# A change to a kernel

A Trainium2 kernel in Tile for eight cores. Each change is traced through the code before it is run; then its result is given, and at the end why.

## The inputs

From the reference program:

~~~python
kernel_name = 'mk_xattn_ffn_d1_seqx_r8_fcc498'
~~~

The reference program's inputs, by name, type and shape, before any split over the cores:

~~~text
x: bfloat16 [16, 128, 256]
ctx_512: bfloat16 [16, 128, 64]
L0_ffn_wg_router: bfloat16 [32, 256]
L0_ffn_w_gate: bfloat16 [32, 256, 176]
L0_ffn_w_up: bfloat16 [32, 256, 176]
L0_ffn_w_down: bfloat16 [32, 176, 256]
L0_ffn_ws_gate: bfloat16 [256, 352]
L0_ffn_ws_up: bfloat16 [256, 352]
L0_ffn_ws_down: bfloat16 [352, 256]
~~~

## The kernel

This version passes the check below.

~~~python
import numpy as np
import ml_dtypes
import concourse.bass as bass
import concourse.tile as tile
from concourse import mybir
from concourse.libnrt import get_dma_mask_from_physical, logical_to_physical_core_id, PhysicalAddress
_N_CORES = 8
BF = mybir.dt.bfloat16
F32 = mybir.dt.float32
ALU = mybir.AluOpType
ACTF = mybir.ActivationFunctionType
AX = mybir.AxisListType
NE = 32
CAP = 768.0
IF_ENG = [mybir.EngineType.PE, mybir.EngineType.DVE, mybir.EngineType.Activation]
def input_shard_spec() -> dict[str, tuple]:
    return {
        "x": (("core_a", "core_b", "hbm"), None, None),
        "ctx_512": (("core_a", "core_b", "hbm"), None, None),
    }
def _const_table():
    p = np.arange(128)
    ident = np.eye(128)
    tri = (p[:, None] < p[None, :]).astype(np.float64)
    sel = np.zeros((128, 4, 128))
    for r in range(4):
        for q in range(128):
            sel[8 * r + q // 16, r, q] = 1.0
    cols = [ident, tri, sel.reshape(128, 512)]
    return np.concatenate(cols, axis=1).astype(ml_dtypes.bfloat16)
def _lt_table():
    t = np.zeros((8, 8, 128))
    for pid in range(8):
        t[pid, :pid, :] = 1.0
    return t.reshape(8, 1024).astype(ml_dtypes.bfloat16)
def kernel(tc: tile.TileContext, ins: dict, outs: list) -> None:
    nc = tc.nc
    out = outs[0]
    x, ctx = ins["x"], ins["ctx_512"]
    wr = ins["L0_ffn_wg_router"]
    wg, wu, wd = ins["L0_ffn_w_gate"], ins["L0_ffn_w_up"], ins["L0_ffn_w_down"]
    sg, su, sd = ins["L0_ffn_ws_gate"], ins["L0_ffn_ws_up"], ins["L0_ffn_ws_down"]
    ctab = nc.inline_tensor(_const_table(), name="ctab")
    ltab = nc.inline_tensor(_lt_table(), name="ltab")
    wt_dram = [nc.dram_tensor(f"wt_dram{b}", [NE, 128], BF) for b in range(2)]
    with (
        tc.sbuf_pool(name="const", bufs=1) as cp,
        tc.sbuf_pool(name="wts", bufs=1) as wp,
        tc.sbuf_pool(name="act", bufs=1) as ap,
        tc.sbuf_pool(name="rot", bufs=4) as rp,
        tc.psum_pool(name="ps", bufs=1) as pp,
    ):
        def order(insts):
            for prev, nxt in zip(insts, insts[1:]):
                tc.add_manual_dep(nxt.ins, prev.ins.name, mybir.DependencyInfo(
                    mybir.DependencyClass.NoSync, mybir.DependencyReason.DATA))
        def pa(shape, dt=F32):
            return pp.tile(shape, dt, tag="a", bufs=3, name="psa")
        def pm(shape, dt=F32):
            return pp.tile(shape, dt, tag="m", bufs=2, name="psm")
        qp = [ap.tile([128, 2, 4, 4, 32], BF, name=f"qp{b}") for b in range(2)]
        kp = ap.tile([128, 4, 4, 32], BF, name="kp")
        ones = cp.tile([128, 128], BF, name="ones")
        recv = [ap.tile([128, 7, 256], BF, name=f"recv{b}") for b in range(2)]
        mhalf = cp.tile([128, 2], F32, name="mhalf")
        vaug = ap.tile([128, 2, 8, 9], BF, name="vaug")
        warm = cp.tile([1, 1], F32, name="warm")
        nc.gpsimd.memset(mhalf[:], -0.5)
        nc.gpsimd.memset(kp[:], 0.0)
        nc.gpsimd.memset(vaug[:, :, :, 8:9], 1.0)
        nc.gpsimd.memset(kp[:, :, :, 8:9], 1.0)
        nc.vector.memset(warm[:], 0.0)
        nc.vector.memset(ones[:], 1.0)
        nc.vector.memset(qp[0][:], 0.0)
        nc.vector.memset(qp[1][:], 0.0)
        xs = ap.tile([128, 2, 256], BF, name="xs")
        nc.sync.dma_start(out=xs[:], in_=x[:, :, :].rearrange("b s e -> s b e"))
        cs = ap.tile([128, 2, 64], BF, name="cs")
        nc.scalar.dma_start(out=cs[:], in_=ctx[:, :, :].rearrange("b s e -> s b e"))
        ca = cp.tile([128, 128], BF, name="ca")
        nc.scalar.dma_start(out=ca[:], in_=ctab[:, 0:128])
        nc.scalar.activation(warm[:], warm[:], ACTF.Exp)
        cb = cp.tile([128, 640], BF, name="cb")
        ident = ca[:, 0:128]
        tri = cb[:, 0:128]
        sel = cb[:, 128:640]
        wrs = cp.tile([NE, 256], BF, name="wrs")
        lt = cp.tile([1, 8, 128], BF, name="lt")
        pid = nc.sync.partition_id()
        wgt, wut = [], []
        for c in range(4):
            g_t = wp.tile([128, 8, 2, 176], BF, name=f"wg{c}")
            u_t = wp.tile([128, 8, 2, 176], BF, name=f"wu{c}")
            for h in range(2):
                lo = 8 * c + 4 * h
                for t_, w_ in ((g_t, wg), (u_t, wu)):
                    nc.sync.dma_start(
                        out=t_[:, 4 * h:4 * h + 4, :, :],
                        in_=w_[lo:lo + 4, :, :].rearrange("e (p k) f -> p e k f", k=2),
                    )
            wgt.append(g_t)
            wut.append(u_t)
            if c == 0:
                nc.sync.dma_start(out=cb[:], in_=ctab[:, 128:768])
                nc.sync.dma_start(out=wrs[:], in_=wr[:, :])
                nc.sync.dma_start(out=lt[:], in_=ltab[bass.ds(pid, 1), :].rearrange("o (r t) -> o r t", r=8))
        rgt = [wp.tile([128, 2, 3, 8, 16], BF, name=f"rg{c}") for c in range(4)]
        rut = [wp.tile([128, 2, 3, 8, 16], BF, name=f"ru{c}") for c in range(4)]
        sgt = wp.tile([128, 2, 384], BF, name="sgt")
        sut = wp.tile([128, 2, 384], BF, name="sut")
        sdt = wp.tile([128, 3, 256], BF, name="sdt")
        nc.sync.dma_start(out=sgt[:, :, 0:352], in_=sg[:, :].rearrange("(p k) f -> p k f", k=2))
        nc.sync.dma_start(out=sut[:, :, 0:352], in_=su[:, :].rearrange("(p k) f -> p k f", k=2))
        nc.sync.dma_start(out=sdt[:, 0:2, :], in_=sd[0:256, :].rearrange("(k p) d -> p k d", p=128))
        nc.sync.dma_start(out=sdt[0:96, 2, :], in_=sd[256:352, :])
        wdf = wp.tile([128, NE, 256], BF, name="wdf")
        wdr = wp.tile([128, 12, 256], BF, name="wdr")
        for c in range(4):
            nc.sync.dma_start(
                out=wdf[:, 8 * c:8 * c + 8, :],
                in_=wd[8 * c:8 * c + 8, 0:128, :].rearrange("e p d -> p e d"),
            )
        for e in range(NE):
            r, pc = divmod(e, 8)
            nc.sync.dma_start(
                out=wdr[16 * pc:16 * pc + 16, 3 * r:3 * r + 3, :],
                in_=wd[e, 128:176, :].rearrange("(j q) d -> q j d", j=3),
            )
        def layernorm_stats(src, tag):
            st = rp.tile([128, 6], F32, name="st", tag=f"st{tag}", bufs=2)
            nc.vector.bn_stats(st[:], src)
            mv = rp.tile([128, 2], F32, name="mv", tag=f"mv{tag}", bufs=2)
            nc.vector.bn_aggr(mv[:], st[:])
            ve = rp.tile([128, 1], F32, name="ve", tag=f"ve{tag}", bufs=2)
            nc.vector.tensor_scalar(ve[:], mv[:, 1:2], 1e-5, None, op0=ALU.add)
            rs = rp.tile([128, 1], F32, name="rs", tag=f"rs{tag}", bufs=2)
            pw = nc.gpsimd.tensor_tensor(rs[:], ve[:], mhalf[:, 0:1], ALU.pow)
            return mv, rs, pw
        ln1 = [layernorm_stats(xs[:, b, :], "q") for b in range(2)]
        pool_seq = [ln1[0][2], ln1[1][2]]
        nc.scalar.copy(kp[:, :, :, 0:8], cs[:].rearrange("p b (j k d) -> p (b j) k d", j=2, k=4))
        nc.scalar.copy(vaug[:, :, :, 0:8], cs[:].rearrange("p b (k d) -> p b k d", k=8))
        sq = rp.tile([128, 16, 8], F32, name="sq", bufs=1)
        cv = cs[:].rearrange("p b (k d) -> p (b k) d", d=8)
        nc.vector.tensor_tensor(sq[:], cv, cv, ALU.mult)
        kn = rp.tile([128, 16], F32, name="kn", bufs=1)
        nc.vector.reduce_sum(kn[:], sq[:], axis=AX.X)
        kb = rp.tile([128, 16], BF, name="kb", bufs=1)
        nc.vector.tensor_scalar(kb[:], kn[:], 110.0, None, op0=ALU.is_gt)
        kps = pm([128, 4, 128], BF)
        for i in range(4):
            nc.tensor.transpose(kps[:, i, :], kp[:, i].rearrange("p k d -> p (k d)"), ident)
        kT = ap.tile([128, 4, 128], BF, name="kT")
        nc.scalar.copy(kT[:], kps[:])
        fps = pm([1, 16])
        nc.tensor.matmul(fps[:], lhsT=ones[:, 0:1], rhs=kb[:], start=True, stop=True)
        flag = ap.tile([1, 1], mybir.dt.int32, name="flag")
        nc.vector.tensor_reduce(flag[:], fps[:], axis=AX.X, op=ALU.max)
        qT = [[ap.tile([128, 4, 128], BF, name=f"qT{b}{j}") for j in range(2)] for b in range(2)]
        def q_transposes(b):
            for j in range(2):
                qps = pm([128, 4, 128], BF)
                for g in range(4):
                    nc.tensor.transpose(qps[:, g, :], qp[b][:, j, g].rearrange("p k d -> p (k d)"), ident)
                if j == 0:
                    nc.vector.tensor_copy(qT[b][j][:], qps[:])
                else:
                    nc.scalar.copy(qT[b][j][:], qps[:])
        for b in range(2):
            for j in range(2):
                nc.vector.tensor_scalar(
                    qp[b][:, j, :, :, 0:8],
                    xs[:, b, 128 * j:128 * j + 128].rearrange("p (k g d) -> p g k d", k=4, g=4),
                    ln1[b][0][:, 0:1], ln1[b][1][:], op0=ALU.subtract, op1=ALU.mult)
            q_transposes(b)
        for b in range(2):
            nc.vector.memset(recv[b][:], 0.0)
        unsafe = nc.values_load(flag[0:1, 0:1], engines=IF_ENG, min_val=0, max_val=1)
        with tc.If(unsafe > 0):
            for b in range(2):
                for j in range(2):
                    mxs = rp.tile([128, 4, 4], F32, name="mxs", bufs=2)
                    for h in range(2):
                        S = pa([128, 2, 4, 128])
                        for k2 in range(2):
                            k = 2 * h + k2
                            for g in range(4):
                                nc.tensor.matmul(
                                    S[:, k2, g, :], lhsT=qT[b][j][32 * k:32 * k + 8, g, :],
                                    rhs=kT[32 * k:32 * k + 8, 2 * b + j, :], start=True, stop=True)
                        nc.vector.tensor_reduce(mxs[:, 2 * h:2 * h + 2, :], S[:], axis=AX.X, op=ALU.max)
                    nc.vector.tensor_scalar(
                        qp[b][:, j, :, :, 8], mxs[:].rearrange("p k g -> p g k"), -1.0, None, op0=ALU.mult)
                q_transposes(b)
        x1, xnT, los, ln2 = [], [], [], []
        for b in range(2):
            o = pm([128, 32, 9])
            for j in range(2):
                for h in range(2):
                    t_ = pa([128, 2, 512])
                    for k2 in range(2):
                        k = 2 * h + k2
                        nc.tensor.matmul(
                            t_[:, k2, :], lhsT=kT[32 * k:32 * k + 9, 2 * b + j, :],
                            rhs=qT[b][j][32 * k:32 * k + 9].rearrange("p g s -> p (g s)"), start=True, stop=True)
                    p_ = rp.tile([128, 8, 128], BF, name="p", tag="P", bufs=4)
                    last_exp = nc.scalar.activation(
                        p_[:].rearrange("p g s -> p (g s)"), t_[:].rearrange("p k s -> p (k s)"), ACTF.Exp,
                        scale=float(1.0 / np.sqrt(8.0)))
                    for i in range(8):
                        kk = 4 * j + 2 * h + i // 4
                        nc.tensor.matmul(o[:, 4 * kk + i % 4, :], lhsT=p_[:, i, :], rhs=vaug[:, b, kk, :], start=True, stop=True)
            rc = rp.tile([128, 32, 1], F32, name="rc", bufs=2)
            nc.vector.reciprocal(rc[:], o[:, :, 8:9])
            at = rp.tile([128, 32, 8], F32, name="at", bufs=2)
            nc.vector.tensor_tensor(at[:], o[:, :, 0:8], rc[:].to_broadcast([128, 32, 8]), ALU.mult)
            x1_ = ap.tile([128, 256], F32, name=f"x1_{b}")
            nc.vector.tensor_tensor(x1_[:], at[:].rearrange("p h d -> p (h d)"), xs[:, b, :], ALU.add)
            mv2, rs2, pw2 = layernorm_stats(x1_[:], "h")
            h_ = ap.tile([128, 256], BF, name=f"hi{b}")
            nc.vector.tensor_scalar(h_[:], x1_[:], mv2[:, 0:1], rs2[:], op0=ALU.subtract, op1=ALU.mult)
            hps = pm([128, 2, 128], BF)
            for k in range(2):
                nc.tensor.transpose(hps[:, k, :], h_[:, k::2], ident)
            hT = ap.tile([128, 2, 128], BF, name=f"hT{b}")
            nc.vector.tensor_copy(hT[:], hps[:])
            xf = rp.tile([128, 256], F32, name="xf", bufs=2)
            xi = nc.gpsimd.tensor_scalar(xf[:], x1_[:], mv2[:, 0:1], rs2[:], op0=ALU.subtract, op1=ALU.mult)
            lo_ = rp.tile([128, 256], BF, name="lo", bufs=2)
            li = nc.gpsimd.tensor_tensor(lo_[:], xf[:], h_[:], ALU.subtract)
            x1.append(x1_)
            xnT.append(hT)
            los.append(lo_)
            ln2.append([pw2, xi, li])
        def pack(c):
            for k in range(2):
                for d_, w_ in ((rgt[c], wgt[c]), (rut[c], wut[c])):
                    packs[c].append(nc.gpsimd.tensor_copy(d_[:, k], w_[:, :, k, 128:176].rearrange("p e (j q) -> p j e q", j=3)))
        packs = [[], [], [], []]
        for c in range(4):
            pack(c)
        order(pool_seq + packs[0] + ln2[0] + packs[1] + ln2[1] + packs[2] + packs[3])
        for t_ in (sgt, sut):
            nc.gpsimd.memset(t_[:, :, 352:384], 0.0)
        nc.gpsimd.memset(sdt[96:128, 2, :], 0.0)
        wrT = cp.tile([128, 2, NE], BF, name="wrT")
        wps = pm([128, 2, NE], BF)
        for k in range(2):
            nc.tensor.transpose(wps[:, k, :], wrs[:, k::2], ident[0:NE, 0:NE])
        nc.vector.tensor_copy(wrT[:], wps[:])
        masks, wgts = [], []
        NEG = -3.0e38
        def route(b):
            lps = pm([128, 2, 128], BF)
            for k in range(2):
                nc.tensor.transpose(lps[:, k, :], los[b][:, k::2], ident)
            loT = rp.tile([128, 2, 128], BF, name="loT", bufs=2)
            nc.vector.tensor_copy(loT[:], lps[:])
            lg = pm([128, NE])
            for i, src in enumerate((xnT[b], loT)):
                for k in range(2):
                    nc.tensor.matmul(lg[:], lhsT=src[:, k, :], rhs=wrT[:, k, :], start=(i + k == 0), stop=(i + k == 2))
            lc = rp.tile([128, NE + 2], F32, name="lc", bufs=2)
            nc.vector.memset(lc[:, NE:NE + 2], NEG)
            nc.vector.tensor_copy(lc[:, 0:NE], lg[:])
            m8 = rp.tile([128, 8], F32, name="m8", bufs=2)
            nc.vector.max(m8[:], lc[:, 0:NE])
            nc.vector.memset(m8[:, 6:8], NEG)
            er = rp.tile([128, NE + 2], F32, name="er", bufs=2)
            nc.vector.match_replace(er[:], m8[:], lc[:], -3.3e38)
            mk = ap.tile([128, NE], BF, name=f"mk{b}")
            nc.vector.tensor_scalar(mk[:], er[:, 0:NE], -3.2e38, None, op0=ALU.is_lt)
            masks.append(mk)
            z = rp.tile([128, NE], F32, name="z", bufs=2)
            nc.vector.tensor_scalar(z[:], lc[:, 0:NE], m8[:, 0:1], -1.0, op0=ALU.subtract, op1=ALU.add)
            sz = rp.tile([128, NE], F32, name="sz", bufs=2)
            si = nc.scalar.activation(sz[:], z[:], ACTF.Silu)
            order([last_exp, si])
            dz = rp.tile([128, NE], F32, name="dz", bufs=2)
            nc.vector.tensor_tensor(dz[:], z[:], sz[:], ALU.subtract)
            nc.vector.reciprocal(dz[:], dz[:])
            ee = rp.tile([128, NE], F32, name="ee", bufs=2)
            nc.vector.tensor_tensor(ee[:], sz[:], dz[:], ALU.mult)
            es = rp.tile([128, NE], F32, name="es", bufs=2)
            nc.vector.tensor_tensor(es[:], ee[:], mk[:], ALU.mult)
            zz = rp.tile([128, 2], F32, name="zz", bufs=2)
            nc.vector.reduce_sum(zz[:, 0:1], ee[:], axis=AX.X)
            nc.vector.reduce_sum(zz[:, 1:2], es[:], axis=AX.X)
            den = rp.tile([128, 1], F32, name="den", bufs=2)
            nc.vector.scalar_tensor_tensor(den[:], zz[:, 0:1], 1e-20, zz[:, 1:2], op0=ALU.mult, op1=ALU.add)
            rd = rp.tile([128, 1], F32, name="rd", bufs=2)
            nc.vector.reciprocal(rd[:], den[:])
            wt = ap.tile([128, NE], F32, name=f"wt{b}")
            nc.vector.tensor_scalar(wt[:], es[:], rd[:], None, op0=ALU.mult)
            wgts.append(wt)
        for b in range(2):
            route(b)
        cps = pm([2, NE])
        for b in range(2):
            nc.tensor.matmul(cps[:], lhsT=ones[:, 0:2], rhs=masks[b][:], start=(b == 0), stop=(b == 1))
        cnt = ap.tile([2, NE], BF, name="cnt")
        nc.vector.tensor_copy(cnt[:], cps[:])
        allc = ap.tile([2, 8, NE], BF, name="allc")
        with tc.collective(replica_groups=[list(range(8))], shared_outs=[allc[:]], sems=1) as cc:
            inc = cc.remote_dma_broadcast_einops(allc[:], cnt[:], remote_sem=cc.sems[0], repeat="R p f -> S p R f")
            cc.wait_inc(cc.sems[0], inc, acquire=[allc[:]])
        tall = [ap.tile([128, 44, 128], BF, name=f"tall{b}") for b in range(2)]
        shh = [ap.tile([128, 3, 128], BF, name=f"shh{b}") for b in range(2)]
        def glu(b, n, gw, uw, dst):
            gu = pa([128, 2, 4, 128])
            g_, u_ = gu[:, 0], gu[:, 1]
            for i in range(n):
                for k in range(2):
                    nc.tensor.matmul(g_[:, i, :], lhsT=gw(i, k), rhs=xnT[b][:, k, :], start=(k == 0), stop=(k == 1))
            for i in range(n):
                for k in range(2):
                    nc.tensor.matmul(u_[:, i, :], lhsT=uw(i, k), rhs=xnT[b][:, k, :], start=(k == 0), stop=(k == 1))
            s_ = rp.tile([128, 4, 128], BF, name="s", tag="silu", bufs=4)
            si = nc.scalar.activation(s_[:, 0:n, :], g_[:, 0:n, :], ACTF.Silu)
            order([last_exp, si])
            return nc.vector.tensor_tensor(dst, s_[:, 0:n, :], u_[:, 0:n, :], ALU.mult)
        def gate_up(b):
            for c in range(4):
                for h in range(2):
                    glu(b, 4,
                        lambda i, k: wgt[c][:, 4 * h + i, k, 0:128],
                        lambda i, k: wut[c][:, 4 * h + i, k, 0:128],
                        tall[b][:, 11 * c + 4 * h:11 * c + 4 * h + 4, :])
                glu(b, 3,
                    lambda i, k: rgt[c][:, k, i].rearrange("p e q -> p (e q)"),
                    lambda i, k: rut[c][:, k, i].rearrange("p e q -> p (e q)"),
                    tall[b][:, 11 * c + 8:11 * c + 11, :])
            return glu(b, 3,
                lambda i, k: sgt[:, k, 128 * i:128 * i + 128],
                lambda i, k: sut[:, k, 128 * i:128 * i + 128],
                shh[b][:, :, :])
        gate_up(0)
        wbc, wrm = [], []
        for b in range(2):
            pos = pm([128, NE])
            nc.tensor.matmul(pos[:], lhsT=tri, rhs=masks[b][:], start=True, stop=False)
            if b == 1:
                nc.tensor.matmul(pos[:], lhsT=ones, rhs=masks[0][:], start=False, stop=False)
            for r in range(8):
                nc.tensor.matmul(pos[:], lhsT=lt[0:1, r, :], rhs=allc[0:1, r, :], start=False, stop=(r == 7))
            wm = rp.tile([128, NE], BF, name="wm", bufs=2)
            nc.vector.scalar_tensor_tensor(wm[:], pos[:], CAP - 0.5, wgts[b][:], op0=ALU.is_lt, op1=ALU.mult)
            wtp = pm([NE, 128], BF)
            nc.tensor.transpose(wtp[:], wm[:], ident)
            wT = rp.tile([NE, 128], BF, name="wT", bufs=2)
            nc.vector.tensor_copy(wT[:], wtp[:])
            nc.scalar.dma_start(out=wt_dram[b][:, :], in_=wT[:])
            rps = pm([128, 4, 128])
            for r in range(4):
                nc.tensor.matmul(rps[:, r, :], lhsT=sel[0:NE, 128 * r:128 * r + 128], rhs=wT[:], start=True, stop=True)
            wr_ = ap.tile([128, 4, 128], BF, name=f"wrm{b}")
            nc.scalar.copy(wr_[:], rps[:])
            wb_ = ap.tile([128, NE, 128], BF, name=f"wbc{b}")
            nc.scalar.dma_start(
                out=wb_[:].rearrange("p e t -> p (e t)"),
                in_=wt_dram[b][:, :].rearrange("e t -> (e t)").unsqueeze(0).to_broadcast([128, NE * 128]),
            )
            wbc.append(wb_)
            wrm.append(wr_)
        last_glu = gate_up(1)
        def down(b):
            y = pm([128, 256])
            for i in range(3):
                nc.tensor.matmul(y[:], lhsT=shh[b][:, i, :], rhs=sdt[:, i, :], start=(i == 0), stop=False)
            for c in range(4):
                t0 = 11 * c
                hh = rp.tile([128, 11, 128], BF, name="hh", bufs=3)
                h0 = nc.vector.tensor_tensor(hh[:, 0:8, :], tall[b][:, t0:t0 + 8, :], wbc[b][:, 8 * c:8 * c + 8, :], ALU.mult)
                h1 = nc.vector.tensor_tensor(
                    hh[:, 8:11, :], tall[b][:, t0 + 8:t0 + 11, :],
                    wrm[b][:, c:c + 1, :].to_broadcast([128, 3, 128]), ALU.mult)
                order([last_glu, h0])
                order([last_glu, h1])
                for i in range(11):
                    rhs = wdf[:, 8 * c + i, :] if i < 8 else wdr[:, 3 * c + i - 8, :]
                    nc.tensor.matmul(y[:], lhsT=hh[:, i, :], rhs=rhs, start=False, stop=(c == 3 and i == 10))
            f_ = ap.tile([128, 256], BF, name=f"fin{b}")
            nc.vector.tensor_tensor(f_[:], y[:], x1[b][:], ALU.add)
            return f_
        N_ENG = 16
        with tc.collective(replica_groups=[list(range(8))], shared_outs=[recv[0][:], recv[1][:]], sems=2) as oc:
            fins = []
            for b in range(2):
                f_ = down(b)
                fins.append(f_)
                nc.sync.dma_start(out=out[b, :, :], in_=f_[:])
                for arm in tc.SwitchCoreId([mybir.EngineType.Pool], n=128):
                    rank = arm.logical % 8
                    root_log = arm.logical - rank
                    if rank != 0:
                        dst = PhysicalAddress.from_phys(logical_to_physical_core_id(root_log))
                        mask = get_dma_mask_from_physical(arm.pa.phys, dst.phys)
                        oc.remote_dma(recv[b][:, rank - 1, :], f_[:], remote_sem=oc.sems[b],
                                      pid=dst.pnc, routing_id=dst.rid, dma_engine_mask=mask)
                    else:
                        oc.wait_entry_barrier(synchronizes=[recv[b][:]])
                        tot = sum(
                            get_dma_mask_from_physical(logical_to_physical_core_id(root_log + r), arm.pa.phys).bit_count()
                            for r in range(1, 8))
                        oc.wait_inc(oc.sems[b], tot, acquire=[recv[b][:]])
                nc.sync.dma_start(
                    out=out[2:16, :, :].rearrange("(r q) s d -> s r q d", q=2)[:, :, b, :],
                    in_=recv[b][:],
                )
~~~

## The check

Each version is built for the chip and then run in the instruction-level simulator with its race detector on. The run must end, and the outputs must be finite and agree with the reference within bounds. A version can fail by a data race, a semaphore race, a deadlock, NaN or inf, wrong values, a read of memory that it has not written, or a refusal by the build. The simulator fills memory that was never written with NaN and refuses most reads of bytes that still belong to an earlier tile. Tile gives a tile its slot at its first write; tiles of one tag take their slots in the order in which the code first writes them, while other ready work may be reordered; a deadlock over slots is found when the kernel is built.

## Change 1, to the kernel above

~~~diff
--- before.py
+++ after.py
@@ -12,6 +12,7 @@
 AX = mybir.AxisListType
 NE = 32
 CAP = 768.0
+N_WARM = 24
 IF_ENG = [mybir.EngineType.PE, mybir.EngineType.DVE, mybir.EngineType.Activation]
 def input_shard_spec() -> dict[str, tuple]:
     return {
@@ -62,9 +63,9 @@
         kp = ap.tile([128, 4, 4, 32], BF, name="kp")
         ones = cp.tile([128, 128], BF, name="ones")
         recv = [ap.tile([128, 7, 256], BF, name=f"recv{b}") for b in range(2)]
-        mhalf = cp.tile([128, 2], F32, name="mhalf")
         vaug = ap.tile([128, 2, 8, 9], BF, name="vaug")
         warm = cp.tile([1, 1], F32, name="warm")
+        mhalf = cp.tile([128, 1], F32, name="mhalf")
         nc.gpsimd.memset(mhalf[:], -0.5)
         nc.gpsimd.memset(kp[:], 0.0)
         nc.gpsimd.memset(vaug[:, :, :, 8:9], 1.0)
@@ -126,17 +127,21 @@
                 out=wdr[16 * pc:16 * pc + 16, 3 * r:3 * r + 3, :],
                 in_=wd[e, 128:176, :].rearrange("(j q) d -> q j d", j=3),
             )
-        def layernorm_stats(src, tag):
-            st = rp.tile([128, 6], F32, name="st", tag=f"st{tag}", bufs=2)
-            nc.vector.bn_stats(st[:], src)
+        def bn(st, i, src):
+            return nc.vector.bn_stats(st[:, i, :], src)
+        def layernorm_stats(st, tag):
             mv = rp.tile([128, 2], F32, name="mv", tag=f"mv{tag}", bufs=2)
-            nc.vector.bn_aggr(mv[:], st[:])
+            ag = nc.vector.bn_aggr(mv[:], st[:])
+            rs = rp.tile([128, 1], F32, name="rs", tag=f"rs{tag}", bufs=2)
             ve = rp.tile([128, 1], F32, name="ve", tag=f"ve{tag}", bufs=2)
-            nc.vector.tensor_scalar(ve[:], mv[:, 1:2], 1e-5, None, op0=ALU.add)
-            rs = rp.tile([128, 1], F32, name="rs", tag=f"rs{tag}", bufs=2)
-            pw = nc.gpsimd.tensor_tensor(rs[:], ve[:], mhalf[:, 0:1], ALU.pow)
-            return mv, rs, pw
-        ln1 = [layernorm_stats(xs[:, b, :], "q") for b in range(2)]
+            ag = nc.vector.tensor_scalar(ve[:], mv[:, 1:2], 1e-5, None, op0=ALU.add)
+            pw = nc.gpsimd.tensor_tensor(rs[:], ve[:], mhalf[:], ALU.pow)
+            return mv, rs, pw, ag
+        ln1 = []
+        for b in range(2):
+            st = rp.tile([128, 1, 6], F32, name="st", tag="stq", bufs=2)
+            bn(st, 0, xs[:, b, :])
+            ln1.append(layernorm_stats(st, "q"))
         pool_seq = [ln1[0][2], ln1[1][2]]
         nc.scalar.copy(kp[:, :, :, 0:8], cs[:].rearrange("p b (j k d) -> p (b j) k d", j=2, k=4))
         nc.scalar.copy(vaug[:, :, :, 0:8], cs[:].rearrange("p b (k d) -> p b k d", k=8))
@@ -163,18 +168,18 @@
                 for g in range(4):
                     nc.tensor.transpose(qps[:, g, :], qp[b][:, j, g].rearrange("p k d -> p (k d)"), ident)
                 if j == 0:
-                    nc.vector.tensor_copy(qT[b][j][:], qps[:])
+                    i_ = nc.vector.tensor_copy(qT[b][j][:], qps[:])
                 else:
                     nc.scalar.copy(qT[b][j][:], qps[:])
+            return i_
         for b in range(2):
             for j in range(2):
                 nc.vector.tensor_scalar(
                     qp[b][:, j, :, :, 0:8],
                     xs[:, b, 128 * j:128 * j + 128].rearrange("p (k g d) -> p g k d", k=4, g=4),
                     ln1[b][0][:, 0:1], ln1[b][1][:], op0=ALU.subtract, op1=ALU.mult)
-            q_transposes(b)
-        for b in range(2):
-            nc.vector.memset(recv[b][:], 0.0)
+            q_last = q_transposes(b)
+        order([q_last] + [nc.vector.memset(recv[b][:], 0.0) for b in range(2)])
         unsafe = nc.values_load(flag[0:1, 0:1], engines=IF_ENG, min_val=0, max_val=1)
         with tc.If(unsafe > 0):
             for b in range(2):
@@ -192,10 +197,13 @@
                     nc.vector.tensor_scalar(
                         qp[b][:, j, :, :, 8], mxs[:].rearrange("p k g -> p g k"), -1.0, None, op0=ALU.mult)
                 q_transposes(b)
-        x1, xnT, los, ln2 = [], [], [], []
+        x1, xnT, los, ln2, dvs = [], [], [], [], []
         for b in range(2):
-            o = pm([128, 32, 9])
+            x1_ = ap.tile([128, 256], F32, name=f"x1_{b}")
+            st = rp.tile([128, 2, 6], F32, name="st", tag="sth", bufs=2)
+            dv = []
             for j in range(2):
+                o = pm([128, 16, 9])
                 for h in range(2):
                     t_ = pa([128, 2, 512])
                     for k2 in range(2):
@@ -209,21 +217,26 @@
                         scale=float(1.0 / np.sqrt(8.0)))
                     for i in range(8):
                         kk = 4 * j + 2 * h + i // 4
-                        nc.tensor.matmul(o[:, 4 * kk + i % 4, :], lhsT=p_[:, i, :], rhs=vaug[:, b, kk, :], start=True, stop=True)
-            rc = rp.tile([128, 32, 1], F32, name="rc", bufs=2)
-            nc.vector.reciprocal(rc[:], o[:, :, 8:9])
-            at = rp.tile([128, 32, 8], F32, name="at", bufs=2)
-            nc.vector.tensor_tensor(at[:], o[:, :, 0:8], rc[:].to_broadcast([128, 32, 8]), ALU.mult)
-            x1_ = ap.tile([128, 256], F32, name=f"x1_{b}")
-            nc.vector.tensor_tensor(x1_[:], at[:].rearrange("p h d -> p (h d)"), xs[:, b, :], ALU.add)
-            mv2, rs2, pw2 = layernorm_stats(x1_[:], "h")
+                        nc.tensor.matmul(o[:, 8 * h + i, :], lhsT=p_[:, i, :], rhs=vaug[:, b, kk, :], start=True, stop=True)
+                rc = rp.tile([128, 16, 1], F32, name="rc", bufs=2)
+                cols = slice(128 * j, 128 * j + 128)
+                dv.append(nc.vector.reciprocal(rc[:], o[:, :, 8:9]))
+                at = rp.tile([128, 16, 8], F32, name="at", bufs=2)
+                dv.append(nc.vector.tensor_tensor(at[:], o[:, :, 0:8], rc[:].to_broadcast([128, 16, 8]), ALU.mult))
+                dv.append(nc.vector.tensor_tensor(
+                    x1_[:, cols], at[:].rearrange("p h d -> p (h d)"), xs[:, b, cols], ALU.add))
+                dv.append(bn(st, j, x1_[:, cols]))
+            mv2, rs2, pw2, ag = layernorm_stats(st, "h")
+            dv.append(ag)
             h_ = ap.tile([128, 256], BF, name=f"hi{b}")
-            nc.vector.tensor_scalar(h_[:], x1_[:], mv2[:, 0:1], rs2[:], op0=ALU.subtract, op1=ALU.mult)
-            hps = pm([128, 2, 128], BF)
+            hi_i = nc.vector.tensor_scalar(h_[:], x1_[:], mv2[:, 0:1], rs2[:], op0=ALU.subtract, op1=ALU.mult)
+            hps = pm([128, 8, 128], BF)
+            for i in range(N_WARM if b == 0 else 0):
+                nc.tensor.transpose(hps[:, 2 + i % 6, :], ident, ident)
             for k in range(2):
                 nc.tensor.transpose(hps[:, k, :], h_[:, k::2], ident)
             hT = ap.tile([128, 2, 128], BF, name=f"hT{b}")
-            nc.vector.tensor_copy(hT[:], hps[:])
+            ht_i = nc.vector.tensor_copy(hT[:], hps[:, 0:2, :])
             xf = rp.tile([128, 256], F32, name="xf", bufs=2)
             xi = nc.gpsimd.tensor_scalar(xf[:], x1_[:], mv2[:, 0:1], rs2[:], op0=ALU.subtract, op1=ALU.mult)
             lo_ = rp.tile([128, 256], BF, name="lo", bufs=2)
@@ -232,6 +245,7 @@
             xnT.append(hT)
             los.append(lo_)
             ln2.append([pw2, xi, li])
+            dvs.append((dv, hi_i, ht_i))
         def pack(c):
             for k in range(2):
                 for d_, w_ in ((rgt[c], wgt[c]), (rut[c], wut[c])):
@@ -247,59 +261,60 @@
         wps = pm([128, 2, NE], BF)
         for k in range(2):
             nc.tensor.transpose(wps[:, k, :], wrs[:, k::2], ident[0:NE, 0:NE])
-        nc.vector.tensor_copy(wrT[:], wps[:])
+        wrt_i = nc.vector.tensor_copy(wrT[:], wps[:])
         masks, wgts = [], []
         NEG = -3.0e38
         def route(b):
+            seq = []
             lps = pm([128, 2, 128], BF)
             for k in range(2):
                 nc.tensor.transpose(lps[:, k, :], los[b][:, k::2], ident)
             loT = rp.tile([128, 2, 128], BF, name="loT", bufs=2)
-            nc.vector.tensor_copy(loT[:], lps[:])
+            seq.append(nc.vector.tensor_copy(loT[:], lps[:]))
             lg = pm([128, NE])
             for i, src in enumerate((xnT[b], loT)):
                 for k in range(2):
                     nc.tensor.matmul(lg[:], lhsT=src[:, k, :], rhs=wrT[:, k, :], start=(i + k == 0), stop=(i + k == 2))
             lc = rp.tile([128, NE + 2], F32, name="lc", bufs=2)
             nc.vector.memset(lc[:, NE:NE + 2], NEG)
-            nc.vector.tensor_copy(lc[:, 0:NE], lg[:])
+            seq.append(nc.vector.tensor_copy(lc[:, 0:NE], lg[:]))
             m8 = rp.tile([128, 8], F32, name="m8", bufs=2)
-            nc.vector.max(m8[:], lc[:, 0:NE])
-            nc.vector.memset(m8[:, 6:8], NEG)
+            seq.append(nc.vector.max(m8[:], lc[:, 0:NE]))
+            seq.append(nc.vector.memset(m8[:, 6:8], NEG))
             er = rp.tile([128, NE + 2], F32, name="er", bufs=2)
-            nc.vector.match_replace(er[:], m8[:], lc[:], -3.3e38)
+            seq.append(nc.vector.match_replace(er[:], m8[:], lc[:], -3.3e38))
             mk = ap.tile([128, NE], BF, name=f"mk{b}")
-            nc.vector.tensor_scalar(mk[:], er[:, 0:NE], -3.2e38, None, op0=ALU.is_lt)
+            seq.append(nc.vector.tensor_scalar(mk[:], er[:, 0:NE], -3.2e38, None, op0=ALU.is_lt))
             masks.append(mk)
             z = rp.tile([128, NE], F32, name="z", bufs=2)
-            nc.vector.tensor_scalar(z[:], lc[:, 0:NE], m8[:, 0:1], -1.0, op0=ALU.subtract, op1=ALU.add)
+            seq.append(nc.vector.tensor_scalar(z[:], lc[:, 0:NE], m8[:, 0:1], -1.0, op0=ALU.subtract, op1=ALU.add))
             sz = rp.tile([128, NE], F32, name="sz", bufs=2)
             si = nc.scalar.activation(sz[:], z[:], ACTF.Silu)
             order([last_exp, si])
             dz = rp.tile([128, NE], F32, name="dz", bufs=2)
-            nc.vector.tensor_tensor(dz[:], z[:], sz[:], ALU.subtract)
-            nc.vector.reciprocal(dz[:], dz[:])
+            seq.append(nc.vector.tensor_tensor(dz[:], z[:], sz[:], ALU.subtract))
+            seq.append(nc.vector.reciprocal(dz[:], dz[:]))
             ee = rp.tile([128, NE], F32, name="ee", bufs=2)
-            nc.vector.tensor_tensor(ee[:], sz[:], dz[:], ALU.mult)
+            seq.append(nc.vector.tensor_tensor(ee[:], sz[:], dz[:], ALU.mult))
             es = rp.tile([128, NE], F32, name="es", bufs=2)
-            nc.vector.tensor_tensor(es[:], ee[:], mk[:], ALU.mult)
+            seq.append(nc.vector.tensor_tensor(es[:], ee[:], mk[:], ALU.mult))
             zz = rp.tile([128, 2], F32, name="zz", bufs=2)
-            nc.vector.reduce_sum(zz[:, 0:1], ee[:], axis=AX.X)
-            nc.vector.reduce_sum(zz[:, 1:2], es[:], axis=AX.X)
+            seq.append(nc.vector.reduce_sum(zz[:, 0:1], ee[:], axis=AX.X))
+            seq.append(nc.vector.reduce_sum(zz[:, 1:2], es[:], axis=AX.X))
             den = rp.tile([128, 1], F32, name="den", bufs=2)
-            nc.vector.scalar_tensor_tensor(den[:], zz[:, 0:1], 1e-20, zz[:, 1:2], op0=ALU.mult, op1=ALU.add)
+            seq.append(nc.vector.scalar_tensor_tensor(den[:], zz[:, 0:1], 1e-20, zz[:, 1:2], op0=ALU.mult, op1=ALU.add))
             rd = rp.tile([128, 1], F32, name="rd", bufs=2)
-            nc.vector.reciprocal(rd[:], den[:])
+            seq.append(nc.vector.reciprocal(rd[:], den[:]))
             wt = ap.tile([128, NE], F32, name=f"wt{b}")
-            nc.vector.tensor_scalar(wt[:], es[:], rd[:], None, op0=ALU.mult)
+            seq.append(nc.vector.tensor_scalar(wt[:], es[:], rd[:], None, op0=ALU.mult))
             wgts.append(wt)
-        for b in range(2):
-            route(b)
+            return seq
+        routes = [route(b) for b in range(2)]
         cps = pm([2, NE])
         for b in range(2):
             nc.tensor.matmul(cps[:], lhsT=ones[:, 0:2], rhs=masks[b][:], start=(b == 0), stop=(b == 1))
         cnt = ap.tile([2, NE], BF, name="cnt")
-        nc.vector.tensor_copy(cnt[:], cps[:])
+        cnt_i = nc.vector.tensor_copy(cnt[:], cps[:])
         allc = ap.tile([2, 8, NE], BF, name="allc")
         with tc.collective(replica_groups=[list(range(8))], shared_outs=[allc[:]], sems=1) as cc:
             inc = cc.remote_dma_broadcast_einops(allc[:], cnt[:], remote_sem=cc.sems[0], repeat="R p f -> S p R f")
@@ -320,21 +335,27 @@
             order([last_exp, si])
             return nc.vector.tensor_tensor(dst, s_[:, 0:n, :], u_[:, 0:n, :], ALU.mult)
         def gate_up(b):
+            tm = []
             for c in range(4):
                 for h in range(2):
-                    glu(b, 4,
+                    tm.append(glu(b, 4,
                         lambda i, k: wgt[c][:, 4 * h + i, k, 0:128],
                         lambda i, k: wut[c][:, 4 * h + i, k, 0:128],
-                        tall[b][:, 11 * c + 4 * h:11 * c + 4 * h + 4, :])
-                glu(b, 3,
+                        tall[b][:, 11 * c + 4 * h:11 * c + 4 * h + 4, :]))
+                tm.append(glu(b, 3,
                     lambda i, k: rgt[c][:, k, i].rearrange("p e q -> p (e q)"),
                     lambda i, k: rut[c][:, k, i].rearrange("p e q -> p (e q)"),
-                    tall[b][:, 11 * c + 8:11 * c + 11, :])
-            return glu(b, 3,
+                    tall[b][:, 11 * c + 8:11 * c + 11, :]))
+            tm.append(glu(b, 3,
                 lambda i, k: sgt[:, k, 128 * i:128 * i + 128],
                 lambda i, k: sut[:, k, 128 * i:128 * i + 128],
-                shh[b][:, :, :])
-        gate_up(0)
+                shh[b][:, :, :]))
+            return tm
+        tm = gate_up(0)
+        r0, r1 = routes
+        order(dvs[0][0] + [dvs[0][1], dvs[0][2]] + dvs[1][0] + [wrt_i] + tm[0:1] + r0[0:5] + [dvs[1][1]] + tm[1:2]
+              + [dvs[1][2]] + r0[5:7] + tm[2:3] + r1[0:1] + r0[7:9] + tm[3:4] + r1[1:7] + tm[4:5]
+              + [cnt_i] + r0[9:] + tm[5:6] + r1[7:9] + tm[6:7] + r1[9:] + tm[7:])
         wbc, wrm = [], []
         for b in range(2):
             pos = pm([128, NE])
@@ -349,20 +370,20 @@
             nc.tensor.transpose(wtp[:], wm[:], ident)
             wT = rp.tile([NE, 128], BF, name="wT", bufs=2)
             nc.vector.tensor_copy(wT[:], wtp[:])
-            nc.scalar.dma_start(out=wt_dram[b][:, :], in_=wT[:])
+            nc.sync.dma_start(out=wt_dram[b][:, :], in_=wT[:])
             rps = pm([128, 4, 128])
             for r in range(4):
                 nc.tensor.matmul(rps[:, r, :], lhsT=sel[0:NE, 128 * r:128 * r + 128], rhs=wT[:], start=True, stop=True)
             wr_ = ap.tile([128, 4, 128], BF, name=f"wrm{b}")
             nc.scalar.copy(wr_[:], rps[:])
             wb_ = ap.tile([128, NE, 128], BF, name=f"wbc{b}")
-            nc.scalar.dma_start(
+            nc.sync.dma_start(
                 out=wb_[:].rearrange("p e t -> p (e t)"),
                 in_=wt_dram[b][:, :].rearrange("e t -> (e t)").unsqueeze(0).to_broadcast([128, NE * 128]),
             )
             wbc.append(wb_)
             wrm.append(wr_)
-        last_glu = gate_up(1)
+        last_glu = gate_up(1)[-1]
         def down(b):
             y = pm([128, 256])
             for i in range(3):
~~~

### Trace

1. Hunks in order.
 - `N_WARM = 24` is added.
 - `mhalf` shrinks to [128,1].
 - `layernorm_stats` takes a filled `st` and also returns its last DVE instruction. `st` becomes [128,1,6] (tag stq) or [128,2,6] (tag sth).
 - `q_transposes` returns its last DVE copy, and the `recv` memsets are ordered behind it.
 - `o` splits into two [128,16,9] tiles of tag "m" per batch. `rc`, `at` and `x1_` work in halves.
 - `hps` grows to [128,8,128] BF, with 24 warm transposes for b == 0 only.
 - `route` and `gate_up` return lists, and one `order(...)` chains nearly all DVE work up to the end of `gate_up(0)`.
 - The `wt_dram` store and load move from `nc.scalar` to `nc.sync`.
 - `last_glu = gate_up(1)[-1]`.

2. `mhalf`: `nc.gpsimd.memset(mhalf[:], -0.5)` fills [128,1], and `nc.gpsimd.tensor_tensor(rs[:], ve[:], mhalf[:], ALU.pow)` has three [128,1] operands, all in SBUF. The reader and writer cover the same bytes.

3. Statistics: does aggregation see every half? For b = 0, `bn(st, j, x1_[:, cols])` writes `st[:, 0, :]` from columns 0..127 and `st[:, 1, :]` from 128..255. `bn_aggr(mv[:], st[:])` then reads both groups. The counts are equal, so the aggregate covers 256 values. For LN1 one group holds all 256. Nothing unwritten is read.

4. `o` indices: the old head index 4*kk + i%4 with kk = 4j + 2h + i//4 equals 16j + 8h + i. The new `o[:, 8 * h + i, :]` within half j is the same head. First trip j=0,h=0 gives 0..7; j=0,h=1 gives 8..15; j=1,h=1 is again local 8..15, global 24..31. `cols` 128*j..128*j+127 is heads 16j..16j+15 of 8 elements. The values agree with the earlier layout.

5. PSUM space: tag "a" holds [128,2,4,128] F32 = 4096 B, two banks by 3 slots = 6 banks. Tag "m" maximum is 2048 B; `hps` at 8*128*2 = 2048 B fits one bank, by 2 slots = 2 banks. The total is 8, which is exactly what the Trainium skill gives per partition.

6. Warm transposes: `hps[:, 2 + i % 6, :]` touches blocks 2..7; the data go to blocks 0 and 1, and `ht_i` copies `hps[:, 0:2, :]`. The Trainium skill says a 2-byte PE transpose overwrites and never accumulates, so clearing the bank's bits harms nothing here. For b = 0 the first write of `hps` needs only `ident`. For b = 1 the loop runs zero times, so the first write is `nc.tensor.transpose(hps[:, k, :], h_[:, k::2], ident)`, which reads `h_` and therefore waits for `hi_i` of b = 1.

7. The chain direction: `order` makes each `nxt` depend on `prev`. The printed list starts `dvs[0][0] + [dvs[0][1], dvs[0][2]] + dvs[1][0] + [wrt_i] + tm[0:1] + r0[0:5] + [dvs[1][1]] + tm[1:2] + [dvs[1][2]] + ...`. So the DVE order is: batch 0 attention, h_0, hT_0, batch 1 attention (9 instructions), `wrt_i`, tm[0], r0[0..4], then h_1, tm[1], hT_1.

8. Tag "m" in code order from the attention: o(0,0), o(0,1), hps0, o(1,0), o(1,1), hps1, wps, lps0, lg0, lps1, lg1, cps, pos0, and so on. With 2 slots:
 - o(0,0) and o(0,1) take the slots; the reads in `dvs[0][0]` release both.
 - hps0 takes a released slot and is freed by `ht_i` of b = 0, third entry of the chain.
 - o(1,0) and o(1,1) are freed by `dvs[1][0]`.
 - hps1 is next. A slot is free, but its first write needs h_1, that is `dvs[1][1]`.

9. Can h_1 run at that moment? It is chained behind `r0[4]`, hence behind `wrt_i`. `wrt_i = nc.vector.tensor_copy(wrT[:], wps[:])` needs the transposes into `wps`. `wps` is a tag "m" tile whose first write follows that of hps1 in the code, and tiles of one tag are first written in code order. So `wps` waits for hps1, hps1 for h_1, h_1 for r0[4], r0[4] for `wrt_i`, and `wrt_i` for `wps`. The circle closes.

10. Does a second slot break it? Two slots are free once `dvs[1][0]` has run, so capacity is not the obstacle; the order of first writes is. r0[0] repeats the circle: `seq.append(nc.vector.tensor_copy(loT[:], lps[:]))` reads `lps0`, and r0[1] reads `lg0`; both are first written after hps1 yet are chained ahead of h_1. For b = 0 there is no such circle, because `dvs[0][1]` and `dvs[0][2]` come straight after `dvs[0][0]`. Before the change nothing chained `wrT`'s copy ahead of h_1, so DVE could compute h_1 once its own inputs were ready.

11. The rest of the chain, were that point passed: `cnt_i` follows r1[1:7], whose entry 5 is the mask `mk1`, and `mk0` is in r0[5:7]; both masks exist. r0[7] needs `sz`, from ScalarE behind `last_exp`, which precedes it. The tm entries use 3 "a" slots and 4 "silu" slots and are chained in their own code order. No further circle appears.

12. `recv` memsets: the list is q_last of b = 1, then two memsets; the remote writes declare `shared_outs` and come much later. The moved DMAs: `wt_dram[b]` is written and then read, both now on `nc.sync`. The Trainium skill says two DMAs on one queue are not ordered, so a completion wait is required; the tensor and the pair of accesses are those Tile tracked when both were issued from `nc.scalar`. How Tile tracks that DRAM tensor is not printed; nothing in the hunk removes a dependency.

13. Weighing: indices, banks, shapes and statistics hold. The circle in step 9 is certain on every schedule that keeps the first-write order within a tag, and it is met while the build assigns slots, ahead of any simulation. The forecast is a deadlock around hps1, `wps` and the DVE chain.

Verdict before the run: it deadlocks (chance of passing: 9 in 100).

### Result

The version deadlocked.

~~~text
concourse.bass_interp.DeadlockException: Deadlock detected!
Tile psa_781 (needed by I-782, InstMatmult from kernel.py::329) is waiting for a slot of tag 'a' of pool 'ps' (bufs=3); all of that tag's slots are held by psa_725, psa_745, psa_765.
If the tiles on a line above must be live at the same time, raise bufs= for their tag or give some of them another tag.
Core 0, ins I-596, InstTensorScalarPtr from kernel.py::232 deadlocked waiting for instruction I-647, InstMatchReplace from kernel.py::285 to start in instruction I-596
Core 0, ins I-598, InstMatmult from kernel.py::237 deadlocked waiting for instruction I-596, InstTensorScalarPtr from kernel.py::232 to complete in instruction I-598
Core 0, ins I-599, InstMatmult from kernel.py::237 deadlocked waiting for instruction I-596, InstTensorScalarPtr from kernel.py::232 to complete in instruction I-599
Core 0, ins I-599, InstMatmult from kernel.py::237 deadlocked waiting for instruction I-598, InstMatmult from kernel.py::237 to start in instruction I-599
Core 0, ins I-601, InstTensorCopy from kernel.py::239 deadlocked waiting for instruction I-599, InstMatmult from kernel.py::237 to complete in instruction I-601
Core 0, ins I-601, InstTensorCopy from kernel.py::239 deadlocked waiting for instruction I-598, InstMatmult from kernel.py::237 to complete in instruction I-601
Core 0, ins I-601, InstTensorCopy from kernel.py::239 deadlocked waiting for instruction I-764, InstTensorTensor from kernel.py::336 to start in instruction I-601
Core 0, ins I-605, InstTensorTensor from kernel.py::243 deadlocked waiting for instruction I-596, InstTensorScalarPtr from kernel.py::232 to complete in instruction I-605
Core 0, ins I-614, InstTensorCopy from kernel.py::252 deadlocked waiting for instruction I-605, InstTensorTensor from kernel.py::243 to start in instruction I-614
Core 0, ins I-615, InstTensorCopy from kernel.py::252 deadlocked waiting for
~~~

## Trying a fix

Step 9 found this circle. I-596 is h_1, the `dvs[1][1]` entry, behind I-647, the `match_replace` of r0[4]; I-601 is hT_1 behind I-764, tm[1]. Slots psa_725, psa_745 and psa_765 belong to tm[0], tm[1] and tm[2], stalled in the same chain. Both entries must precede `wrt_i` and r0[0:5].

~~~diff
--- before.py
+++ after.py
@@ -354,6 +354,6 @@
         tm = gate_up(0)
         r0, r1 = routes
-        order(dvs[0][0] + [dvs[0][1], dvs[0][2]] + dvs[1][0] + [wrt_i] + tm[0:1] + r0[0:5] + [dvs[1][1]] + tm[1:2]
-              + [dvs[1][2]] + r0[5:7] + tm[2:3] + r1[0:1] + r0[7:9] + tm[3:4] + r1[1:7] + tm[4:5]
+        order(dvs[0][0] + [dvs[0][1], dvs[0][2]] + dvs[1][0] + tm[0:1] + [dvs[1][1]] + tm[1:2]
+              + [dvs[1][2]] + [wrt_i] + r0[0:5] + r0[5:7] + tm[2:3] + r1[0:1] + r0[7:9] + tm[3:4] + r1[1:7] + tm[4:5]
               + [cnt_i] + r0[9:] + tm[5:6] + r1[7:9] + tm[6:7] + r1[9:] + tm[7:])
         wbc, wrm = [], []
~~~

The chain now reads hps1, wps, lps0, lg0, lps1, lg1 and cps in their order of first write, so two "m" slots suffice. tm[0] and tm[1] use tag "a" and need only batch 0 inputs. Pool reaches pw2 of batch 1 after packs[1], which needs no DVE result from later in the chain. The remaining risk is a second fault behind the build: the warm transposes, the two statistics groups, or the moved `wt_dram` DMAs. Chance of passing: 86 in 100.

The patched version passed the check.

The pass confirms that the new chain admits a slot assignment; it does not test the regrouping piece by piece, and the patched version was not run on a chip. The patch cures the fault. It gives up `wrt_i` and `r0[0:5]` as DVE work ahead of h_1. "Both entries must precede" is too strict: only `dvs[1][1]` must, since `wps`, `lps` and `lg` could pass through the slot that hps1 leaves free. Opening the b = 1 `hps` later in the code was another place to mend.

## Why change 1 failed

The deciding rule comes from the stated check: tiles of one tag are first written in the order in which the code writes them. A manual order may not ask for the reverse, and a free slot does not help. Before the change no manual edge tied h_1 to the readers of later tag "m" tiles, so DVE could compute it once its own inputs were ready.

On a chip. The build stops while the instructions are being ordered, so no program exists and nothing reaches a chip.

The trace in hindsight. Step 9 decided it, and steps 7 and 10 hold with it: the order of the chain, and a free slot told apart from the order of first writes. The trace did not foresee the line about tag "a", which is a consequence of the same chain.

Step 12 left the tracking of `wt_dram` open. The patched version keeps both DMAs on `nc.sync` and passes, which settles it for the simulator. The same pass bears out steps 2 to 6, whose lines the repair leaves alone.

To carry over. When a manual order is laid over instructions that read tiles of one rotating tag, list the tiles by first write and check that no instruction needed for an earlier tile's first write is chained behind a reader of a later tile. Check the slots as well: the last use of a tile must not be chained behind a reader of a later tile that can only get its slot from that release.
